# A change to a kernel

A Trainium2 kernel in raw Bass. Each change is traced through the code before it is run; then its result is given, and at the end why.

## The inputs

From the reference program:

~~~python
kernel_name = 'mk_flamingo_gated_d2_seqx_r4_77de40'
~~~

The reference program's inputs, by name, type and shape:

~~~text
x: float32 [128, 128, 256]
ctx_1024: float32 [128, 128, 256]
mask_Bx1x1xS2_ik0: int32 [128, 1, 1, 128]
g_xattn: float32 [2]
g_ffn: float32 [2]
L0_xattn_Wq: float32 [256, 256]
L0_xattn_bq: float32 [256]
L0_xattn_Wk: float32 [256, 256]
L0_xattn_bk: float32 [256]
L0_xattn_Wv: float32 [256, 256]
L0_xattn_bv: float32 [256]
L0_xattn_Wo: float32 [256, 256]
L0_xattn_bo: float32 [256]
L0_ffn_Wr: float32 [256, 8]
L0_ffn_W1: float32 [8, 256, 1024]
L0_ffn_W2: float32 [8, 1024, 256]
L1_xattn_Wq: float32 [256, 256]
L1_xattn_bq: float32 [256]
L1_xattn_Wk: float32 [256, 256]
L1_xattn_bk: float32 [256]
L1_xattn_Wv: float32 [256, 256]
L1_xattn_bv: float32 [256]
L1_xattn_Wo: float32 [256, 256]
L1_xattn_bo: float32 [256]
L1_ffn_W_fc: float32 [1024, 256]
L1_ffn_ln_w: float32 [1024]
L1_ffn_ln_b: float32 [1024]
L1_ffn_W_proj: float32 [256, 1024]
~~~

## The kernel

This version passes the check below. Parts that the changes do not touch are left out, as marked.

~~~python
from contextlib import ExitStack
import numpy as np
import concourse.bass as bass
from concourse import mybir
F32 = mybir.dt.float32
BF16 = mybir.dt.bfloat16
I32 = mybir.dt.int32
U32 = mybir.dt.uint32
ALU = mybir.AluOpType
ACT = mybir.ActivationFunctionType
AX = mybir.AxisListType
P = 128
D = 256
DC = D // P
H = 16
DH = D // H
NB = H // 2
ROWS = 3 * DH
E = 8
# ... lines 20 to 25 left out
def steps(eng, n):
# ... lines 27 to 29 left out
    if n > 4:
        with eng.Fori(0, (n - 4) // (2 * pairs)) as j:
# ... lines 32 to 36 left out
def first(b, k):
    return isinstance(b, int) and b < k
def last(b, n, k):
    return isinstance(b, int) and b >= n - k
def quads(eng, n):
    for r in range(4):
        yield r, r, 0
    if n > 8:
        with eng.Fori(1, n // 4 - 1) as j:
# ... lines 46 to 49 left out
def octets(eng, n):
    for r in range(8):
        yield r, r, 0
    with eng.Fori(1, n // 8 - 1) as j:
# ... lines 54 to 60 left out
    K.signals.append(nc.alloc_semaphore(name=name))
# ... lines 62 to 65 left out
    K.signals = []
def setup(nc, ctx, K):
    def sb(name, shape, dt=F32):
        return ctx.enter_context(nc.sbuf_tensor(name, shape, dt))
    def sem(name):
        return ctx.enter_context(nc.semaphore(name))
    n = K.n
    K.xres = sb("xres", [P, n * D])
    K.ident = sb("ident", [P, P])
    K.ones = sb("ones", [P, P])
    K.gates = sb("gates", [P, 4])
    K.ln2 = sb("ln2", [P, n, 2])
    K.slot = sb("slot", [P, n], U32)
    K.read = sb("read", [P, n], U32)
    K.wexp = sb("wexp", [P, n])
    K.wself = sb("wself", [P, n])
    K.half = sb("half", [P, 1])
# ... lines 83 to 85 left out
    K.passed = sem("passed")
    with nc.Block() as block:
        @block.gpsimd
        def _(pool):
# ... lines 90 to 92 left out
            pool.memset(K.half[:, :], -0.5).then_inc(made, 1)
# ... lines 94 to 102 left out
            act.wait_ge(loaded, 32)
            act.activation(K.gates[:, :], K.gates[:, :], ACT.Tanh).then_inc(gated, 1)
            act.wait_ge(gated, 1)
def transpose_square(pe, bank, rows, ident):
    for ki in range(DC):
        for ko in range(DC):
# ... lines 109 to 122 stand in the diff
class Batch:
    def __init__(self, r, j, off):
        k = r + off
        self.b = 4 * j + k
        self.half = k % 2
        self.pair = 2 * j + k // 2
        self.buf = (k // 2) % 2
        self.quad = j + k // 4
def cross_attention(nc, ctx, K):
    def sb(name, shape, dt=F32):
        return ctx.enter_context(nc.sbuf_tensor("a_" + name, shape, dt))
    def psum(name, cols=512):
        return ctx.enter_context(nc.psum_tensor("a_" + name, [P, cols], F32))
    def sem(name):
        return new_signal(nc, K, "a_" + name)
    n = K.n
# ... lines 139 to 148 left out
    identb = sb("identb", [P, P], BF16)
# ... lines 150 to 154 left out
    vz = sb("vz", [P, 4, H, 2 * DH])
    onesz = sb("onesz", [P, 2, 2 * DH])
    sbank, stbank = psum("s", 1024), psum("st", 1024)
    pvbank, fbank, qkbank, obank = psum("pv"), psum("f"), psum("qk"), psum("o")
    with ExitStack() as prep, nc.Block() as block:
# ... lines 160 to 178 left out
        banks = [pvbank, fbank, qkbank, obank]
# ... lines 180 to 226 left out
        def _(dve):
# ... lines 228 to 233 left out
            dve.tensor_copy(identb[:, :], K.ident[:, :]).then_inc(w_ready, 1)
# ... lines 235 to 245 left out
            dve.scalar_tensor_tensor(wq[:, 1].rearrange("p c d -> p (c d)"), banks[0][:, :], scale,
                                     wq[:, 0].rearrange("p c d -> p (c d)"), ALU.mult, ALU.subtract).then_inc(w_ready, 1)
            for i, w in ((1, wk), (2, wv)):
                dve.tensor_tensor(w[:, 1].rearrange("p c d -> p (c d)"), banks[i][:, :],
                                  w[:, 0].rearrange("p c d -> p (c d)"), ALU.subtract).then_inc(w_ready, 1)
# ... lines 251 to 254 left out
            for i in range(3):
                dve.wait_ge(piece, 2 * i + 1)
                dve.tensor_copy(pieces[:, i, :], rest[:, i, :]).then_inc(piece, 1)
                if i < 2:
                    dve.wait_ge(piece, 2 * i + 2)
                    dve.tensor_tensor(rest[:, i + 1, :], rest[:, i, :], pieces[:, i, :], ALU.subtract
# ... lines 261 to 275 left out
    negm = sb("negm", [P, 2, NB])
    parts = sb("parts", [P, 2, 2, NB], BF16)
    nm = sb("nm", [2 * H, P], BF16)
    coT = sb("coT", [P, D])
    t = sb("t", [P, D])
    tT = sb("tT", [P, D])
# ... lines 282 to 288 stand in the diff
    wrote_first, wrote_second, wrote_low = sem("high_written"), sem("high_written_again"), sem("low_written")
    bn1, mv1s, ve1s, rs1s, sh1s, xhs = (sem(x) for x in ("bn1", "mv1", "ve1", "rs1", "shift1", "xhat"))
    tin, xhi, xlo, pj, sh, sl = (sem(x) for x in ("in_mm", "in_high", "in_low", "proj_mm", "proj_high", "proj_low"))
    smm, maxs, ngm, nhi, nlo, nms = (sem(x) for x in ("score_mm", "max", "neg_mm", "neg_high", "neg_low", "neg"))
    stmm, exps, vmm, vzs, pvs, rds, cos = (sem(x) for x in (
        "scoreT_mm", "exp", "v_mm", "v", "pv_mm", "rden", "co"))
    ymm, xress, bn2, mv2s, ve2s, rs2s, ln2s = (sem(x) for x in ("y_mm", "xres", "bn2", "mv2", "ve2", "rs2", "ln2"))
    sh2s = sem("shift2")
    ts, ttm, tts, lgm, lgs = (sem(x) for x in ("t", "tT_mm", "tT", "logit_mm", "logit"))
    READS, NEGS = 5, 3
    def row(b):
        return K.xres[:, bass.ds(b * D, D)]
    def norm(b, i):
        return K.ln2[:, bass.ds(b, 1), i:i + 1].rearrange("p a c -> p (a c)")
    def projection(s, r, j):
        which = (r + 1) % 2
        return which, Batch(r, j, 5 - which)
    SECOND, LOW = (1, 2), (2, 1)
    def image(which, at, i):
        return K.stacked[which, bass.ds(at.pair, 1), :, i * DH:(i + 1) * DH, :].rearrange(
# ... lines 309 to 311 left out
    with nc.Block() as block:
        @block.sync
        def _(sp):
            def write_stage(s, which, at):
                sp.wait_ge(sh, s + 6)
                sp.sem_inc(K.passed, 1)
                sp.dma_start(image(which, at, SECOND[which]), staged(0)).then_inc(wrote_second, 16)
                sp.wait_ge(sl, s + 6)
                sp.sem_inc(K.passed, 1)
                sp.dma_start(image(which, at, LOW[which]), staged(1)).then_inc(wrote_low, 16)
            def read_masks(at):
                if not first(at.pair, 2):
                    sp.wait_ge(stmm, 4 * at.pair - 4)
                    sp.sem_inc(K.passed, 1)
                sp.dma_start(kst[ROWS:ROWS + 65:64, at.buf, :, :],
                             bass.AP(tensor=K.mask_rows.tensor, offset=at.pair * PT, ap=[[0, 2], [0, NB], [1, PT]])
                             ).then_inc(stl[at.buf], 16)
            def read_stacks(s, at):
                sp.wait_ge(wrote_first, 16 * (s + 4))
                sp.sem_inc(K.passed, 1)
                sp.wait_ge(wrote_second, 16 * (s + 4))
                sp.sem_inc(K.passed, 1)
                sp.wait_ge(wrote_low, 16 * (s + 4))
                sp.sem_inc(K.passed, 1)
                for which, stack in enumerate((qst, kst)):
                    for tt in range(2):
                        source = K.stacked[which, bass.ds(at.pair, 1), tt, :, :]
                        sp.dma_start(stack[64 * tt:64 * tt + ROWS, at.buf, :, :].rearrange("r b k -> r (b k)"),
                                     source.rearrange("o r x -> (o r) x")).then_inc(stl[at.buf], 16)
            def drop_mask(at):
                sp.wait_ge(smm, 2 * at.b + 2)
                sp.dma_start(kst[ROWS:ROWS + 65:64, at.buf, :, at.half * P:(at.half + 1) * P], zrow[:, :, :]
                             ).then_inc(negd[at.half], 16)
            def place_max(at):
                sp.wait_ge(nms, at.b + 1)
                for tt in range(2):
# ... lines 348 to 359 stand in the diff
            for s, r, j in slots(sp, n):
                which, at = projection(s, r, j)
                if inside(s, n):
                    place_max(Batch(r, j, 0))
# ... lines 364 to 369 stand in the diff
                    drop_mask(Batch(r, j, 1))
                if inside(at.b, n):
                    write_stage(s, which, at)
            sp.wait_ge(zeroed, 16 * n)
        @block.gpsimd
        def _(pool):
            def front(b):
                pool.wait_ge(mv1s, b + 1)
                pool.sem_inc(K.passed, 1)
# ... lines 379 to 382 left out
                pool.tensor_tensor(rs1[:, :], ve1[:, :], K.half[:, :], ALU.pow).then_inc(rs1s, 1)
                pool.wait_ge(rs1s, b + 1)
                pool.sem_inc(K.passed, 1)
                pool.tensor_scalar(sh1[:, :], mv1[:, 0:1], rs1[:, 0:1], -1.0, ALU.mult, ALU.mult).then_inc(sh1s, 1)
            def after(b):
                pool.wait_ge(mv2s, b + 1)
                pool.sem_inc(K.passed, 1)
                pool.tensor_scalar(ve2[:, :], mv2[:, 1:2], LN_EPS, 1.0, ALU.add, ALU.mult).then_inc(ve2s, 1)
                pool.wait_ge(ve2s, b + 1)
                if not first(b, 1):
                    pool.wait_ge(ts, b)
                pool.tensor_tensor(rs2[:, :], ve2[:, :], K.half[:, :], ALU.pow).then_inc(rs2s, 1)
                pool.wait_ge(rs2s, b + 1)
                pool.sem_inc(K.passed, 1)
# ... lines 397 to 407 stand in the diff
            def scores(at, u):
                if u == 0:
                    pe.wait_ge(stl[at.buf], 16 * READS * (at.quad + 1))
                if not first(at.b, 1) or u:
                    pe.wait_ge(maxs, 2 * at.b + u)
                for i in range(NB // 2):
                    for tt in range(2):
                        rows = slice(64 * tt, 64 * tt + ROWS + 1)
                        cols = slice(at.half * P, (at.half + 1) * P)
                        blk = u * (NB // 2) + i
                        mm = pe.matmul(sbank[:, tt * 512 + i * P:tt * 512 + (i + 1) * P], qst[rows, at.buf, blk, cols],
                                       kst[rows, at.buf, blk, cols], start=True, stop=True)
                mm.then_inc(smm, 1)
            def scores_turned(at, u):
                if u == 0:
                    pe.wait_ge(negd[at.half], 16 * NEGS * (at.pair + 1))
                if not first(at.b, 1) or u:
                    pe.wait_ge(exps, 2 * at.b + u)
                for i in range(NB // 2):
                    for tt in range(2):
                        rows = slice(64 * tt, 64 * tt + ROWS + 3)
                        cols = slice(at.half * P, (at.half + 1) * P)
                        blk = u * (NB // 2) + i
                        mm = pe.matmul(stbank[:, tt * 512 + i * P:tt * 512 + (i + 1) * P], kst[rows, at.buf, blk, cols],
                                       qst[rows, at.buf, blk, cols], start=True, stop=True)
                mm.then_inc(stmm, 1)
            def project_v(s, r, at):
                pe.wait_ge(xlo, at.b + 1)
                if not first(s - 2, 0):
                    pe.wait_ge(xress, s - 1)
                elif not first(at.b, 1):
                    pe.wait_ge(vzs, at.b)
                k = 0
                for xp, wp in ((0, 0), (0, 1), (1, 0)):
                    for c in range(DC):
                        mm = pe.matmul(obank[:, 0:D], xT[:, at.buf, 1, xp, c, at.half * P:(at.half + 1) * P],
                                       wv[:, wp, c, :], start=k == 0, stop=k == 5)
                        k += 1
# ... lines 446 to 454 stand in the diff
                    pe.transpose(fbank[:, c * P:(c + 1) * P], xhat[:, c * P:(c + 1) * P], K.ident[:, :])
                for c in range(DC):
# ... lines 457 to 465 stand in the diff
                for tt in range(2):
                    for i in range(NB // 2):
                        h = u * NB + 2 * i + tt
                        pe.matmul(pvbank[32 * i:32 * i + 32, u * P:(u + 1) * P], vz[:, buf, h, :],
                                  pT[:, u, tt, i, :], start=tt == 0, stop=tt == 1)
                for tt in range(2):
                    for i in range(NB // 2):
                        mm = pe.matmul(pvbank[32 * i:32 * i + 32, D + u * P:D + (u + 1) * P], onesz[:, tt, :],
                                       pT[:, u, tt, i, :], start=tt == 0, stop=tt == 1)
                mm.then_inc(pvs, 1)
            def turn_t(s, b):
# ... lines 477 to 484 stand in the diff
                    mm = pe.transpose(fbank[:, c * P:(c + 1) * P], t[:, c * P:(c + 1) * P], K.ident[:, :])
                mm.then_inc(ttm, 1)
            def project(s, which, at):
                pe.wait_ge(xlo, at.b + 2)
                if not first(s + 5, 1):
                    pe.wait_ge(sl, s + 5)
                w = (wq, wk)[which]
                for m in range(DC):
                    k = 0
                    for wp, xp in ((0, 0), (0, 1), (1, 0)):
                        for c in range(DC):
                            mm = pe.matmul(qkbank[:, m * PT:(m + 1) * PT], w[:, wp, c, m * P:(m + 1) * P],
                                           xT[:, at.buf, which, xp, c, :], start=k == 0, stop=k == 5)
                            k += 1
                mm.then_inc(pj, 1)
            def route(b):
                pe.wait_ge(tts, b + 1)
                for c in range(DC):
                    mm = pe.matmul(fbank[:, D:D + E], tT[:, c * P:(c + 1) * P], wr[:, c, :],
                                   start=c == 0, stop=c == DC - 1)
                mm.then_inc(lgm, 1)
            def out_project(s, b):
                pe.wait_ge(cos, b + 1)
                pe.wait_ge(vzs, min(s + AHEAD_V + 1, n) if isinstance(s, int) else s + AHEAD_V + 1)
                if not first(b, 1):
                    pe.wait_ge(xress, b)
                pe.matmul(obank[:, 0:D], ones3[:, :], brow[:, :], start=True, stop=False)
# ... lines 512 to 538 stand in the diff
                    turn_t(s, s - 2)
                if inside(at.b, n):
                    project(s, which, at)
                if inside(s, n):
                    scores_turned(Batch(r, j, 0), 0)
                if inside(s - 2, n):
# ... lines 545 to 559 stand in the diff
                    act.wait_ge(pvs, 2 * b + u - 1)
                act.sem_inc(K.passed, 1)
                act.activation(pT[:, u].rearrange("p t i k -> p (t i k)"), stbank[:, :], ACT.Exp,
                               bias=maddT[:, bass.ds(b, 1)]).then_inc(exps, 1)
            def v_out(at, buf):
                act.wait_ge(vmm, at.b + 1)
                if not first(at.b, 4):
                    act.wait_ge(pvs, 2 * at.b - 6)
                to = vz[:, buf].rearrange("p (b t) e -> p b (t e)", t=2).rearrange("p b (x d) -> p b x d", d=DH)
                act.activation(to[:, :, 0:4:3, :], obank[:, 0:D].rearrange("p (b t d) -> p b t d", t=2, d=DH), ACT.Copy
                               ).then_inc(vzs, 1)
            def inputs_high(at):
                act.wait_ge(tin, at.b + 1)
                act.activation(xT[:, at.buf, :, 0, :, at.half * P:(at.half + 1) * P],
                               fbank[:, :].rearrange("p (s c k) -> p s c k", s=2, c=DC), ACT.Copy).then_inc(xhi, 1)
            def normalise_in(b):
                act.wait_ge(sh1s, b + 1)
                if not first(b, 1):
                    act.wait_ge(tin, b)
                act.sem_inc(K.passed, 1)
                act.activation(xhat[:, :], row(b), ACT.Identity, bias=sh1[:, 0:1], scale=rs1[:, 0:1]).then_inc(xhs, 1)
            def t_out(b):
# ... lines 582 to 584 left out
                act.activation(tT[:, :], fbank[:, 0:D], ACT.Copy).then_inc(tts, 1)
            def normalise_out(b):
# ... lines 587 to 589 left out
                act.sem_inc(K.passed, 1)
                act.activation(t[:, :], row(b), ACT.Identity, bias=sh2[:, 0:1], scale=rs2[:, 0:1]).then_inc(ts, 1)
# ... lines 592 to 600 left out
                    cp = act.activation(stg[:, 0, m, :], qkbank[:, m * PT:(m + 1) * PT], ACT.Identity,
                                        bias=bias[:, which, m:m + 1])
                cp.then_inc(sh, 1)
            for s, r, j in slots(act, n):
                which, at = projection(s, r, j)
                if inside(s, n):
# ... lines 607 to 616 stand in the diff
                if inside(at.b, n):
                    project_high(s, which)
                if inside(s, n):
                    exponents(s, 0)
                if inside(at.b, n):
                    write_first(s, which, at)
                if inside(s + AHEAD_STATS, n):
                    normalise_in(s + AHEAD_STATS)
        @block.vector
        def _(dve):
# ... lines 627 to 665 stand in the diff
                dve.wait_ge(pvs, 2 * b + 2)
                if not first(b, 1):
                    dve.wait_ge(ymm, b)
                dve.reciprocal(coT[:, :], pvbank[:, D:2 * D]).then_inc(rds, 1)
                dve.wait_ge(rds, b + 1)
                dve.tensor_tensor(coT[:, :], pvbank[:, 0:D], coT[:, :], ALU.mult).then_inc(cos, 1)
            def logits_out(b):
                dve.wait_ge(lgm, b + 1)
                dve.tensor_copy(K.logits[:, bass.ds(b, 1), :].rearrange("p a e -> p (a e)"), fbank[:, D:D + E]
                                ).then_inc(lgs, 1)
            def project_low(s, which):
# ... lines 677 to 679 left out
                for m in range(DC):
                    ins = dve.scalar_tensor_tensor(stg[:, 1, m, :], qkbank[:, m * PT:(m + 1) * PT],
                                                   bias[:, which, m:m + 1], stg[:, 0, m, :], ALU.add, ALU.subtract)
                ins.then_inc(sl, 1)
            for s, r, j in slots(dve, n):
                which, at = projection(s, r, j)
                if inside(s - 2, n):
# ... lines 687 to 692 stand in the diff
                    inputs_low(Batch(r, j, AHEAD_TURN))
                if inside(s - 1, n):
# ... lines 695 to 701 stand in the diff
                    project_low(s, which)
            dve.wait_ge(lgs, n)
def assign_slots(nc, ctx, K):
    n = K.n
    ne = n * E
    def sb(name, shape, dt=F32):
        return ctx.enter_context(nc.sbuf_tensor("b_" + name, shape, dt))
    def sem(name):
        return new_signal(nc, K, "b_" + name)
# ... lines 711 to 736 left out
    with nc.Block() as block:
# ... lines 738 to 762 left out
        def _(dve):
# ... lines 764 to 774 left out
            dve.tensor_tensor(ex[:, :, :], lg, over_experts(top[:, :]), ALU.subtract).then_inc(shifted, 1)
# ... lines 776 to 792 left out
            link(dve.tensor_tensor(run[:, :, :], run[:, :, :], tot[:, :, :], ALU.subtract))
# ... lines 794 to 807 left out
            link(dve.tensor_tensor(slotf[:, :], slotf[:, :], spare[:, :], ALU.subtract))
# ... lines 809 to 819 left out
    K.staging = sb("staging", [P, FC * D])
    K.w1 = sb("w1", [P, 2, 2, DC * FF], BF16)
    K.w2 = sb("w2", [P, 2, 2, FC * D], BF16)
def load_w1(eng, K, e, to, loaded):
    eng.dma_start(to[:, :].rearrange("p (c f) -> p c f", c=DC),
                  K.W1[bass.ds(e, 1)].rearrange("a (c p) f -> p (a c) f", p=P)).then_inc(loaded, 16)
def load_w2(eng, K, e, to, loaded):
    eng.dma_start(to[:, :].rearrange("p (c d) -> p c d", c=FC),
                  K.W2[bass.ds(e, 1)].rearrange("a (c p) d -> p (a c) d", p=P)).then_inc(loaded, 16)
# ... lines 829 to 831 left out
    K.wf = sb("wf", [P, DC, FF], BF16)
    K.wp = sb("wp", [P, FC, D], BF16)
    K.lnw_col = sb("lnw", [P, FC])
    K.u1, K.gu2 = sb("u1", [P, D]), sb("gu2", [P, D])
def dispatch(nc, ctx, K):
# ... lines 837 to 839 left out
    def sem(name):
        return new_signal(nc, K, "c_" + name)
    t = sb("t", [P, D])
    halves = sb("halves", [P, 8, 2, D], BF16)
    at = sb("at", [P, 8], U32)
# ... lines 845 to 858 left out
    with nc.Block() as block:
        @block.scalar
        def _(act):
            act.wait_ge(shifted, 1)
            for b, p, h in octets(act, n):
                if not first(b, 8):
                    act.wait_ge(sent[p], 16 * h)
                act.activation(at[:, p:p + 1], K.slot[:, bass.ds(b, 1)], ACT.Copy).then_inc(named, 1)
                act.activation(halves[:, p, 0, :], K.xres[:, bass.ds(b * D, D)], ACT.Identity,
                               bias=shift[:, bass.ds(b, 1)],
                               scale=K.ln2[:, bass.ds(b, 1), 1:2].rearrange("p a c -> p (a c)")
                               ).then_inc(highs, 1)
        @block.gpsimd
        def _(pool):
            for b, p, h in octets(pool, n):
                pool.wait_ge(named, b + 1)
                pool.wait_ge(lows_done, b + 1)
                pool.sem_inc(K.passed, 1)
                pool.indirect_dma_start(
                    out=K.parts[:, :], out_offset=bass.IndirectOffsetOnAxis(ap=at[:, p:p + 1], axis=0),
# ... lines 879 to 914 left out
        def _(dve):
# ... lines 916 to 920 left out
            def lows(b0, b1):
                for b in range(b0, b1):
# ... lines 923 to 928 left out
                    dve.tensor_tensor(halves[:, b % 8, 1, :], t[:, :], halves[:, b % 8, 0, :], ALU.subtract
# ... lines 930 to 943 left out
            for k in range(2):
                link(dve.tensor_scalar(low[:, :], raw[k][:, :], nthr[:, k:k + 1], None, ALU.is_lt))
                lows(16 + 8 * k, 20 + 8 * k)
                link(dve.scalar_tensor_tensor(raw[k][:, :], raw[k][:, :], thr[:, k:k + 1], low[:, :],
                                              ALU.is_gt, ALU.subtract))
                lows(20 + 8 * k, 24 + 8 * k)
            dve.sem_inc(tern, 2)
# ... lines 951 to 969 left out
            for i, w in enumerate((K.w1, K.w2)):
# ... lines 971 to 973 left out
                dve.tensor_tensor(w[:, 0, 1, :], raw[i][:, :], w[:, 0, 0, :], ALU.subtract).then_inc(wsplit, 1)
# ... lines 975 to 981 left out
def experts(nc, ctx, K):
# ... lines 983 to 990 left out
    def sem(name):
        return new_signal(nc, K, "d_" + name)
# ... lines 993 to 1002 left out
    def groups(eng):
        with eng.Fori(0, E // 2) as j:
            for i in range(2 * ng):
                yield 2 * ng * j + i, i, j
    with nc.Block() as block:
        @block.sync
        def _(sp):
            def rows_turned(q, p):
                for part in range(2):
                    for c in range(DC):
                        at = part * D + c * P
                        sp.dma_start(tT[:, p, part, c, :], K.parts[bass.ds(q * G, G), at:at + P], transpose=True
# ... lines 1015 to 1017 left out
            with sp.Fori(1, E * ng // 2) as k:
# ... lines 1019 to 1022 left out
        def _(pool):
            def split(e, ep, free):
                for i, (load, w) in enumerate(((load_w1, w1), (load_w2, w2))):
                    pool.sem_inc(K.passed, 1)
# ... lines 1027 to 1030 left out
                    pool.sem_inc(K.passed, 1)
                    pool.tensor_copy(w[:, ep, 0, :], staging[:, :]).then_inc(wc, 1)
                    pool.wait_ge(wc, 2 * e - 1 + i)
                    pool.tensor_tensor(w[:, ep, 1, :], staging[:, :], w[:, ep, 0, :], ALU.subtract
                                       ).then_inc(wsplit, 1)
                    pool.wait_ge(wsplit, 2 * e + 1 + i)
            pool.sem_inc(wsplit, 2)
# ... lines 1038 to 1042 left out
        def _(pe):
# ... lines 1044 to 1064 left out
            pe.sem_inc(used, RING)
# ... lines 1066 to 1076 left out
        def _(act):
            act.sem_inc(ysa, 1)
            act.sem_inc(stored, 16)
# ... lines 1080 to 1095 left out
        def _(dve):
            dve.sem_inc(hl, 2)
            dve.sem_inc(ysd, 1)
            for q, i, j in groups(dve):
                for f in range(FC):
                    dve.wait_ge(hh, q * FC + f + 1)
                    dve.scalar_tensor_tensor(hT[:, f % RING, 1, :], hb[f % 2][:, 0:G], 0.0, hT[:, f % RING, 0, :],
                                             ALU.max, ALU.subtract).then_inc(hl, 1)
# ... lines 1104 to 1108 left out
def combine_and_correlate(nc, ctx, K):
# ... lines 1110 to 1115 left out
    def sem(name):
        return new_signal(nc, K, "e_" + name)
# ... lines 1118 to 1123 left out
    with ExitStack() as prep, nc.Block() as block:
# ... lines 1125 to 1130 left out
        parts, placed = sem("parts"), sem("parts_placed")
        @block.sync
        def _(sp):
# ... lines 1134 to 1138 left out
            sp.wait_ge(parts, 6)
# ... lines 1140 to 1164 left out
        def _(dve):
# ... lines 1166 to 1175 left out
            dve.tensor_scalar(rest[:, 0, D:DX], banks[7][0:1, 0:1], float(P), None, ALU.mult).then_inc(parts, 1)
            for i in range(3):
                dve.wait_ge(parts, 2 * i + 1)
                dve.tensor_copy(part[:, i, :], rest[:, i, :]).then_inc(parts, 1)
                if i < 2:
                    dve.wait_ge(parts, 2 * i + 2)
                    dve.tensor_tensor(rest[:, i + 1, :], rest[:, i, :], part[:, i, :], ALU.subtract
                                      ).then_inc(parts, 1)
# ... lines 1184 to 1187 left out
    at = sb("at", [P, AHEAD], U32)
# ... lines 1189 to 1200 left out
    ctl = [sem("ctx0"), sem("ctx1")]
# ... lines 1202 to 1206 left out
    with nc.Block() as block:
# ... lines 1208 to 1215 left out
        def _(pool):
            def gather(b, r):
# ... lines 1218 to 1220 left out
                pool.sem_inc(K.passed, 1)
                pool.indirect_dma_start(
                    out=eo[:, r, :], out_offset=None, in_=K.eout[:, :],
                    in_offset=bass.IndirectOffsetOnAxis(ap=at[:, r:r + 1], axis=0)).then_inc(got[r], 16)
            def deviation(b, p):
# ... lines 1226 to 1228 left out
                pool.sem_inc(K.passed, 1)
# ... lines 1230 to 1233 left out
                pool.tensor_tensor(rs[:, p:p + 1], ve[:, :], K.half[:, :], ALU.pow).then_inc(rss, 1)
# ... lines 1235 to 1269 left out
        def _(act):
            def weigh(b, r, h):
                act.wait_ge(got[r], 16 * h + 16)
                if not first(b, 2):
                    act.wait_ge(xs, b - 1)
                act.activation(u[:, r % 2, :], eo[:, r, :], ACT.Identity, bias=shift[:, bass.ds(b, 1)],
                               scale=K.wexp[:, bass.ds(b, 1)]).then_inc(us, 1)
# ... lines 1277 to 1280 left out
            for b, r, h in quads(act, n):
# ... lines 1282 to 1287 left out
                act.activation(cf[:, p, 0:D], cb[p][:, 0:D], ACT.Copy).then_inc(cfs, 1)
# ... lines 1289 to 1291 left out
                act.activation(xfT[:, :], xb[p][:, 0:D], ACT.Copy).then_inc(xfs, 1)
        @block.vector
        def _(dve):
            def row_of(b):
                return K.xres[:, bass.ds(b * D, D)]
            def name_row(b, r):
                dve.tensor_copy(at[:, r:r + 1], K.read[:, bass.ds(b, 1)]).then_inc(ats, 1)
# ... lines 1299 to 1302 left out
            def stats(b):
# ... lines 1304 to 1306 left out
                dve.sem_inc(K.passed, 1)
                dve.bn_stats(st[:, :], row_of(b)).then_inc(bn, 1)
            def aggregate(b, p):
# ... lines 1310 to 1313 left out
                dve.sem_inc(K.passed, 1)
                dve.bn_aggr(mv[:, p, :], st[:, :]).then_inc(mvs, 1)
            def normalise(b, p):
# ... lines 1317 to 1319 left out
                dve.tensor_scalar(xh[:, p, :], row_of(b), mv[:, p, 0:1], rs[:, p:p + 1],
                                  ALU.subtract, ALU.mult).then_inc(xhs, 1)
# ... lines 1322 to 1328 left out
            def keep_sum(b):
                dve.wait_ge(prods, b + 1)
                dve.tensor_copy(K.spec[:, bass.ds(b, 1)], pc[:, :]).then_inc(ps, 1)
# ... lines 1332 to 1367 left out
    def sem(name):
        return new_signal(nc, K, "f_" + name)
# ... lines 1370 to 1418 left out
def delayed_values(nc, ctx, K):
# ... lines 1420 to 1423 left out
    def sem(name):
        return new_signal(nc, K, "g_" + name)
# ... lines 1426 to 1473 left out
    ld = [sem(f"ld{r}") for r in range(4)]
    amm, aTs, ymm, pre, xs = (sem(x) for x in ("a_mm", "aT", "y_mm", "preadded", "x"))
    circ = K.circ
    with nc.Block() as block:
        @block.sync
        def _(sp):
            for b, r, h in quads(sp, n):
                if not first(b, 4):
                    sp.wait_ge(amm, b - 3)
                sp.dma_start(cin[:, r, :], K.ctx[bass.ds(b, 1)].rearrange("a p d -> p (a d)")
                             ).then_inc(ld[r], 16)
                sp.dma_start(ci[:, r, :], bass.AP(tensor=circ.tensor, offset=b * 2 * P + 1, ap=[[1, P], [1, P]])
                             ).then_inc(ld[r], 16)
        @block.gpsimd
        def _(pool):
            for b, p, h in steps(pool, n):
                row = K.xres[:, bass.ds(b * D, D)]
                pool.tensor_tensor(row, row, gbias[:, :], ALU.add).then_inc(pre, 1)
        @block.tensor
        def _(pe):
# ... lines 1494 to 1501 left out
            for b, r, h in quads(pe, n):
                p = r % 2
                pe.wait_ge(ld[r], 32 * h + 32)
# ... lines 1505 to 1524 left out
        def _(dve):
            for b, p, h in steps(dve, n):
                dve.wait_ge(ymm, b + 1)
                dve.wait_ge(pre, b + 1)
                row = K.xres[:, bass.ds(b * D, D)]
                dve.scalar_tensor_tensor(row, ybank[p][:, 0:D], g, row, ALU.mult, ALU.add).then_inc(xs, 1)
            dve.wait_ge(xs, n)
def ternary_ffn(nc, ctx, K):
# ... lines 1533 to 1542 left out
    def sem(name):
        return new_signal(nc, K, "h_" + name)
# ... lines 1545 to 1571 left out
    with nc.Block() as block:
# ... lines 1573 to 1638 left out
        def _(act):
            def high(q):
# ... lines 1641 to 1643 left out
                act.activation(xp[:, :, 0, :], xh[:, :, :], ACT.Copy).then_inc(th, 1)
# ... lines 1645 to 1661 left out
            def sum_out(q):
# ... lines 1663 to 1665 left out
                act.activation(s12[:, :], sbank[:, :], ACT.Copy).then_inc(s12s, 1)
# ... lines 1667 to 1682 left out
        def _(pool):
            half4 = K.half[:, 0:1].broadcast_to([P, SC])
            def deviation(q):
                pool.wait_ge(mvs, SC * (q + 1))
                pool.sem_inc(K.passed, 1)
# ... lines 1688 to 1692 left out
            def deviation2(q):
                pool.wait_ge(vars_, q + 1)
                pool.sem_inc(K.passed, 1)
# ... lines 1696 to 1723 left out
        def _(sp):
            def keep(q):
                sp.wait_ge(th, q + 1)
                sp.sem_inc(K.passed, 1)
                sp.wait_ge(tl, q + 1)
                sp.sem_inc(K.passed, 1)
                sp.dma_start(K.parts[bass.ds(q * G, G), :].rearrange("(s p) d -> p s d", p=P),
                             xp[:, :, :, :].rearrange("p s a d -> p s (a d)")).then_inc(kept, 16)
            def turn(q, p):
                sp.wait_ge(kept, 16 * (q + 1))
                sp.sem_inc(K.passed, 1)
                if not first(q, 2):
                    sp.wait_ge(hmm, (q - 1) * FC)
                sp.sem_inc(K.passed, 1)
# ... lines 1738 to 1751 left out
        def _(dve):
            def row(q, s):
                return K.xres[:, bass.ds((q * SC + s) * D, D)]
            def stats(q):
                for s in range(SC):
                    dve.sem_inc(K.passed, 1)
                    dve.bn_stats(st[:, s, :], row(q, s)).then_inc(bns, 1)
                if not first(q, 1):
                    dve.wait_ge(ves, q)
                for s in range(SC):
                    dve.wait_ge(bns, SC * q + s + 1)
                    dve.sem_inc(K.passed, 1)
# ... lines 1764 to 1772 left out
            def low_part(q):
# ... lines 1774 to 1776 left out
                dve.tensor_tensor(xp[:, :, 1, :], xh[:, :, :], xp[:, :, 0, :], ALU.subtract).then_inc(tl, 1)
            def chunk(q, f):
                dve.wait_ge(hh, q * FC + f + 1)
                dve.scalar_tensor_tensor(hT[:, f % RH, 1, :], hf[:, f, :], lnw[:, f:f + 1],
                                         hT[:, f % RH, 0, :], ALU.mult, ALU.subtract).then_inc(hl, 1)
# ... lines 1782 to 1784 left out
            def moments(q):
                dve.wait_ge(sum_mm, q + 1)
                dve.tensor_scalar(m12[:, :].rearrange("p (k s) -> p k s", k=2),
                                  sbank[:, 0:2 * SC].rearrange("p (s k) -> p k s", k=2), 1.0 / FF, None, ALU.mult
                                  ).then_inc(m12s, 1)
                dve.wait_ge(m12s, q + 1)
                dve.tensor_tensor(msq[:, :], m12[:, 0:SC], m12[:, 0:SC], ALU.mult).then_inc(msqs, 1)
                dve.wait_ge(msqs, q + 1)
                dve.tensor_tensor(var[:, :], m12[:, SC:2 * SC], msq[:, :], ALU.subtract).then_inc(vars_, 1)
# ... lines 1794 to 1840 left out
def build(nc, K):
    K.stacked = nc.dram_tensor("stacked", (2, K.n // 2, 2, ROWS, NB * 2 * P), BF16, kind="Internal").ap()
    K.mask_rows = nc.dram_tensor("mask_rows", (K.n // 2, 2 * P), BF16, kind="Internal").ap()
    K.parts = nc.dram_tensor("parts", (E * K.cap + K.n * P, 2 * D), BF16, kind="Internal").ap()
# ... lines 1845 to 1863 left out
        K.spec = ctx.enter_context(nc.sbuf_tensor("spec", [P, K.n], F32))
# ... lines 1865 to 1900 left out
def _program(nc, arrays, n, cap):
    K = Kernel()
    K.n, K.cap = n, cap
    K.group = max(g for g in (128, 256, 384, 512) if cap % g == 0)
    K.signals = []
    def given(*names):
        return [nc.dram_tensor(name, arrays[name].shape, mybir.dt.from_np(arrays[name].dtype),
                               kind="ExternalInput").ap() for name in names]
    K.x, K.ctx, K.mask, K.g_xattn, K.g_ffn = given("x", "ctx", "mask", "g_xattn", "g_ffn")
    K.Wq0, K.Wk0, K.Wv0, K.Wo0 = given("Wq0", "Wk0", "Wv0", "Wo0")
    K.bq0, K.bk0, K.bv0, K.bo0 = given("bq0", "bk0", "bv0", "bo0")
    K.Wr, K.W1, K.W2 = given("Wr", "W1", "W2")
    K.Wq1, K.Wk1, K.Wv1, K.Wo1 = given("Wq1", "Wk1", "Wv1", "Wo1")
    K.bq1, K.bk1, K.bv1, K.bo1 = given("bq1", "bk1", "bv1", "bo1")
    K.Wfc, K.lnw, K.lnb, K.Wpr = given("Wfc", "lnw", "lnb", "Wpr")
    K.dft, K.idft, K.mask_parts = given("dft", "idft", "mask_parts")
    K.rank, K.start, K.spare = given("rank", "start", "spare")
    K.out = nc.dram_tensor("out", (n, P, D), F32, kind="ExternalOutput").ap()
    K.disp = nc.dram_tensor("disp", (E * cap + n * P, D), F32, kind="Internal").ap()
    K.eout = nc.dram_tensor("eout", (E * cap, D), F32, kind="Internal").ap()
    K.circ = nc.dram_tensor("circ", (n, 2 * P), F32, kind="Internal").ap()
# ... lines 1922 to 1932 left out
~~~

## The check

Each version is built for the chip and then run in the instruction-level simulator with its race detector on. The run must end, and the outputs must be finite and agree with the reference within bounds. A version can fail by a data race, a semaphore race, a deadlock, NaN or inf, wrong values, a read of memory that it has not written, or a refusal by the build. The simulator fills memory that was never written with NaN and refuses most reads of bytes that still belong to an earlier tile.

## Change 1, to the kernel above

~~~diff
--- before.py
+++ after.py
@@ -109,14 +109,14 @@
             mm = pe.transpose(bank[:, ki * D + ko * P:ki * D + (ko + 1) * P],
                               rows[:, ko, ki * P:(ki + 1) * P], ident[:, :])
     return mm
-AHEAD_LOAD, AHEAD_STATS, AHEAD_TURN, AHEAD_V = 8, 7, 6, 2
+AHEAD_ROW, AHEAD_LOAD, AHEAD_STATS, AHEAD_TURN, AHEAD_V = 9, 8, 7, 6, 2
 def slots(eng, n):
-    for s in range(-AHEAD_LOAD, 4):
+    for s in range(-AHEAD_ROW, 4):
         yield s, s % 4, s // 4
-    with eng.Fori(1, n // 4 - 2) as j:
+    with eng.Fori(1, n // 4 - 3) as j:
         for r in range(4):
             yield 4 * j + r, r, j
-    for s in range(n - 8, n + 2):
+    for s in range(n - 12, n + 2):
         yield s, s % 4, s // 4
 def inside(b, n):
     return not isinstance(b, int) or 0 <= b < n
@@ -282,7 +282,8 @@
     st1, st2 = sb("st1", [P, 6]), sb("st2", [P, 6])
     mv1, mv2, ve1, ve2 = sb("mv1", [P, 2]), sb("mv2", [P, 2]), sb("ve1", [P, 1]), sb("ve2", [P, 1])
     rs1, sh1, rs2, sh2 = sb("rs1", [P, 1]), sb("sh1", [P, 1]), sb("rs2", [P, 1]), sb("sh2", [P, 1])
-    ld = [sem("ld0"), sem("ld1")]
+    rowl = [sem("row0"), sem("row1")]
+    ctxl = [sem("ctx0"), sem("ctx1")]
     stl = [sem("stack0"), sem("stack1")]
     negd = [sem("neg0"), sem("neg1")]
     zeroed = sem("zeroed")
@@ -348,12 +349,13 @@
                     base = 64 * tt + ROWS + 1
                     sp.dma_start(qst[base:base + 2, at.buf, :, at.half * P:(at.half + 1) * P],
                                   nm[tt * H:(tt + 1) * H, :]).then_inc(negd[at.half], 16)
+            def load_row(at):
+                sp.dma_start(row(at.b), K.x[bass.ds(at.b, 1)].rearrange("a p d -> p (a d)")).then_inc(rowl[at.half], 16)
             def load(at):
                 if not first(at.b, 2):
                     sp.wait_ge(tin, at.b - 1)
-                sp.dma_start(row(at.b), K.x[bass.ds(at.b, 1)].rearrange("a p d -> p (a d)")).then_inc(ld[at.half], 16)
                 sp.dma_start(cin[:, at.half, :], K.ctx[bass.ds(at.b, 1)].rearrange("a p d -> p (a d)")
-                             ).then_inc(ld[at.half], 16)
+                             ).then_inc(ctxl[at.half], 16)
                 zr = E * K.cap // n
                 sp.dma_start(K.parts[bass.ds(at.b * zr, zr), :].rearrange("r d -> (r d)").rearrange("(p k) -> p k", p=P),
                              zeros[:, :]).then_inc(zeroed, 16)
@@ -364,6 +366,8 @@
                 if r % 2 == 0 and inside(s + 2, n):
                     read_masks(Batch(r, j, 2))
                     read_stacks(s, Batch(r, j, 2))
+                if inside(s + AHEAD_ROW, n):
+                    load_row(Batch(r, j, AHEAD_ROW))
                 if inside(s + AHEAD_LOAD, n):
                     load(Batch(r, j, AHEAD_LOAD))
                 if inside(s + 1, n):
@@ -397,11 +401,20 @@
                 pool.tensor_scalar(sh2[:, :], mv2[:, 0:1], rs2[:, 0:1], -1.0, ALU.mult, ALU.mult).then_inc(sh2s, 1)
                 pool.tensor_copy(norm(b, 0), mv2[:, 0:1]).then_inc(ln2s, 1)
                 pool.tensor_copy(norm(b, 1), rs2[:, :]).then_inc(ln2s, 1)
+            def max_parts(b):
+                pool.wait_ge(maxs, 2 * b + 2)
+                if not first(b, 1):
+                    pool.wait_ge(ngm, b)
+                pool.tensor_copy(parts[:, :, 0, :], negm[:, :, :]).then_inc(nhi, 1)
+                pool.wait_ge(nhi, b + 1)
+                pool.tensor_tensor(parts[:, :, 1, :], negm[:, :, :], parts[:, :, 0, :], ALU.subtract).then_inc(nlo, 1)
             for s, r, j in slots(pool, n):
                 if inside(s - 2, n):
                     after(s - 2)
                 if inside(s + AHEAD_STATS, n):
                     front(s + AHEAD_STATS)
+                if inside(s + 1, n):
+                    max_parts(s + 1)
             pool.wait_ge(ln2s, 2 * n)
         @block.tensor
         def _(pe):
@@ -446,9 +459,9 @@
                 mm.then_inc(vmm, 1)
             def turn_inputs(s, at):
                 pe.wait_ge(xhs, at.b + 1)
-                pe.wait_ge(ld[at.half], 32 * (at.pair + 1))
-                if not first(s, 0):
-                    pe.wait_ge(nms, s + 1)
+                pe.wait_ge(ctxl[at.half], 16 * (at.pair + 1))
+                if not first(s, 3):
+                    pe.wait_ge(lgs, s - 2)
                 elif not first(at.b, 1):
                     pe.wait_ge(xlo, at.b)
                 for c in range(DC):
@@ -457,9 +470,11 @@
                     mm = pe.transpose(fbank[:, D + c * P:D + (c + 1) * P], cin[:, at.half, c * P:(c + 1) * P],
                                       K.ident[:, :])
                 mm.then_inc(tin, 1)
-            def weigh(at, u, buf):
+            def weigh(s, at, u, buf):
                 pe.wait_ge(exps, 2 * at.b + u + 1)
                 if u == 0:
+                    if inside(s, n):
+                        pe.wait_ge(nms, s + 1)
                     pe.wait_ge(vzs, at.b + 1)
                     if not first(at.b, 1):
                         pe.wait_ge(cos, at.b)
@@ -477,8 +492,6 @@
                 pe.wait_ge(ts, b + 1)
                 if inside(s + AHEAD_TURN, n):
                     pe.wait_ge(xlo, s + AHEAD_TURN + 1)
-                elif inside(s, n):
-                    pe.wait_ge(nms, s + 1)
                 else:
                     pe.wait_ge(lgs, b)
                 for c in range(DC):
@@ -512,27 +525,29 @@
                 for c in range(DC):
                     mm = pe.matmul(obank[:, 0:D], coT[:, c * P:(c + 1) * P], wo[:, c, :], start=False, stop=c == DC - 1)
                 mm.then_inc(ymm, 1)
-            def turn_max(s, b):
+            def turn_max(b):
                 pe.wait_ge(nlo, b + 1)
-                if inside(s - 2, n):
-                    pe.wait_ge(lgs, s - 1)
-                else:
-                    pe.wait_ge(xlo, s + AHEAD_TURN + 1)
-                pe.matmul(fbank[0:2 * H, 0:P], parts[:, :, :, :].rearrange("p t l b -> p (t l b)"), identb[:, :],
+                if not first(b, 2):
+                    pe.wait_ge(cos, b - 1)
+                elif not first(b, 1):
+                    pe.wait_ge(nms, b)
+                pe.matmul(pvbank[0:2 * H, 0:P], parts[:, :, :, :].rearrange("p t l b -> p (t l b)"), identb[:, :],
                           start=True, stop=True).then_inc(ngm, 1)
             for s, r, j in slots(pe, n):
                 which, at = projection(s, r, j)
                 if inside(s - 1, n):
                     scores_turned(Batch(r, j, -1), 1)
+                if inside(s, n):
+                    turn_max(s)
+                if inside(s + AHEAD_TURN, n):
+                    turn_inputs(s, Batch(r, j, AHEAD_TURN))
                 if inside(s + AHEAD_V, n):
                     project_v(s, r, Batch(r, j, AHEAD_V))
-                if inside(s + AHEAD_TURN, n):
-                    turn_inputs(s, Batch(r, j, AHEAD_TURN))
                 if inside(s + 1, n):
                     scores(Batch(r, j, 1), 0)
                 if inside(s - 1, n):
-                    weigh(Batch(r, j, -1), 0, (r - 1) % 4)
-                    weigh(Batch(r, j, -1), 1, (r - 1) % 4)
+                    weigh(s, Batch(r, j, -1), 0, (r - 1) % 4)
+                    weigh(s, Batch(r, j, -1), 1, (r - 1) % 4)
                 if inside(s + 1, n):
                     scores(Batch(r, j, 1), 1)
                 if inside(s - 2, n):
@@ -545,15 +560,13 @@
                     route(s - 2)
                 if inside(s - 1, n):
                     out_project(s, s - 1)
-                if inside(s + 1, n):
-                    turn_max(s, s + 1)
         @block.scalar
         def _(act):
             def max_out(at):
                 act.wait_ge(ngm, at.b + 1)
                 if not first(at.b, 1):
                     act.wait_ge(negd[1 - at.half], 16 * NEGS * (at.pair if at.half == 0 else at.pair + 1))
-                act.activation(nm[:, :], fbank[0:2 * H, 0:P], ACT.Copy).then_inc(nms, 1)
+                act.activation(nm[:, :], pvbank[0:2 * H, 0:P], ACT.Copy).then_inc(nms, 1)
             def exponents(b, u):
                 act.wait_ge(stmm, 2 * b + u + 1)
                 if not first(b, 1):
@@ -607,10 +620,10 @@
                     max_out(Batch(r, j, 0))
                 if inside(s - 1, n):
                     exponents(s - 1, 1)
+                if inside(s + AHEAD_TURN, n):
+                    inputs_high(Batch(r, j, AHEAD_TURN))
                 if inside(s + AHEAD_V, n):
                     v_out(Batch(r, j, AHEAD_V), (r + AHEAD_V) % 4)
-                if inside(s + AHEAD_TURN, n):
-                    inputs_high(Batch(r, j, AHEAD_TURN))
                 if inside(s - 2, n):
                     normalise_out(s - 2)
                     t_out(s - 2)
@@ -627,39 +640,37 @@
             def residual(b):
                 dve.wait_ge(ymm, b + 1)
                 dve.scalar_tensor_tensor(row(b), obank[:, 0:D], g, row(b), ALU.mult, ALU.add).then_inc(xress, 1)
+            def stats_out(b):
                 dve.wait_ge(xress, b + 1)
+                dve.sem_inc(K.passed, 1)
+                dve.bn_stats(st2[:, :], row(b)).then_inc(bn2, 1)
+            def moments_out(b):
+                dve.wait_ge(bn2, b + 1)
                 if not first(b, 1):
                     dve.wait_ge(ln2s, 2 * b)
-                dve.sem_inc(K.passed, 1)
-                dve.bn_stats(st2[:, :], row(b)).then_inc(bn2, 1)
-                dve.wait_ge(bn2, b + 1)
                 dve.sem_inc(K.passed, 1)
                 dve.bn_aggr(mv2[:, :], st2[:, :]).then_inc(mv2s, 1)
             def unit_max(b, u):
                 dve.wait_ge(smm, 2 * b + u + 1)
+                if u == 0 and not first(b, 1):
+                    dve.wait_ge(nlo, b)
                 half = NB // 2
                 dve.tensor_reduce(negm[:, :, u * half:(u + 1) * half],
                                   sbank[:, :].rearrange("p (t i k) -> p t i k", t=2, i=half), AX.X, ALU.max, negate=True
                                   ).then_inc(maxs, 1)
-            def max_parts(b):
-                dve.wait_ge(maxs, 2 * b + 2)
-                if not first(b, 1):
-                    dve.wait_ge(ngm, b)
-                dve.tensor_copy(parts[:, :, 0, :], negm[:, :, :]).then_inc(nhi, 1)
-                dve.wait_ge(nhi, b + 1)
-                dve.tensor_tensor(parts[:, :, 1, :], negm[:, :, :], parts[:, :, 0, :], ALU.subtract).then_inc(nlo, 1)
             def inputs_low(at):
                 dve.wait_ge(xhi, at.b + 1)
                 cols = slice(at.half * P, (at.half + 1) * P)
                 dve.tensor_tensor(xT[:, at.buf, :, 1, :, cols], fbank[:, :].rearrange("p (s c k) -> p s c k", s=2, c=DC),
                                   xT[:, at.buf, :, 0, :, cols], ALU.subtract).then_inc(xlo, 1)
             def stats(at):
-                dve.wait_ge(ld[at.half], 32 * (at.pair + 1))
-                if not first(at.b, 1):
-                    dve.wait_ge(sh1s, at.b)
+                dve.wait_ge(rowl[at.half], 16 * (at.pair + 1))
                 dve.sem_inc(K.passed, 1)
                 dve.bn_stats(st1[:, :], row(at.b)).then_inc(bn1, 1)
-                dve.wait_ge(bn1, at.b + 1)
+            def moments(b):
+                dve.wait_ge(bn1, b + 1)
+                if not first(b, 1):
+                    dve.wait_ge(sh1s, b)
                 dve.sem_inc(K.passed, 1)
                 dve.bn_aggr(mv1[:, :], st1[:, :]).then_inc(mv1s, 1)
             def context(b):
@@ -687,6 +698,12 @@
                     residual(s - 2)
                 if inside(s + AHEAD_STATS, n):
                     stats(Batch(r, j, AHEAD_STATS))
+                if inside(s - 2, n):
+                    stats_out(s - 2)
+                if inside(s + AHEAD_STATS, n):
+                    moments(s + AHEAD_STATS)
+                if inside(s - 2, n):
+                    moments_out(s - 2)
                 if inside(s + 1, n):
                     unit_max(s + 1, 0)
                 if inside(s + AHEAD_TURN, n):
@@ -695,7 +712,6 @@
                     context(s - 1)
                 if inside(s + 1, n):
                     unit_max(s + 1, 1)
-                    max_parts(s + 1)
                 if inside(s - 2, n):
                     logits_out(s - 2)
                 if inside(at.b, n):
~~~

### Trace

1. Hunks in order.
- `slots`: starts at -9, loop to `n//4-3`, tail from n-12.
- `ld` becomes `rowl` and `ctxl`.
- SP: `load_row` (xres, `rowl`), and `load` keeps cin on `ctxl`.
- SP loop: `load_row` at s+9.
- Pool: gains `max_parts` (negm, parts, nhi, nlo).
- PE `turn_inputs`: waits ctxl, then `lgs` or `xlo`. `weigh`: waits `nms`. `turn_t`: loses an `nms` branch.
- PE `turn_max`: fbank to pvbank, moved from slot s-1 to slot s. `turn_inputs` moves ahead of `project_v`.
- ACT: `max_out` reads pvbank. `inputs_high` moves ahead of `v_out`.
- DVE: stats split into `stats`/`moments` and `stats_out`/`moments_out` (st1, mv1, st2, mv2). `unit_max` waits `nlo`, and `max_parts` leaves.

2. Slots. The old loop ended at s = 4(n/4-3)+3 = n-9, then n-8. The new one ends at n-13, then n-12. The largest symbolic row is n-13+9 = n-4, in range. At s=-9, r=3 and j=-3, so `Batch(3,-3,9)` has k=12, b=0, half 0, pair 0. Indices close.

3. `rowl`. Load 0 is issued at s=-9 and load 2 at s=-7, both on `rowl[0]`. `load(0)` and `load(1)` carry no wait, so both row loads can be in flight while `stats(0)` waits for 16. The Trainium skill's DMA page warns that two DMAs in flight on one semaphore can satisfy a wait early. In steady state, `load_row(s+9)` follows `tin >= s+6` from slot s-1, and none of the waits ahead of it covers row s+7, which may still be outstanding. This is a possible semaphore fault. `wrote_second` is similar: the wait for 16*(s+4) at slot s comes after slot s-1 issued write number s+5. That version passes, so the checker may accept one queue's DMAs sharing a count. This stays open as a risk.

4. cin. `load(b)` still waits `tin >= b-1`, so batch b-2 has been turned before its half is refilled. `turn_inputs` waits `ctxl` for 16*(pair+1). The row reaches PE through xhs, which follows stats. Closed.

5. `max_parts` on Pool. Operands negm and parts are SBUF, so the PSUM ban does not apply. negm is complete at `maxs >= 2b+2`. parts is free at `ngm >= b`, and the copy is waited for through `nhi`. DVE rewrites negm only after `nlo >= b`. Closed for data.

6. pvbank. At slot s, `turn_max(s)` waits `cos >= s-1`, meaning context(s-2) has read the bank. b=0 follows the prep block, and b=1 waits `nms >= 1`, before weigh(0), which comes later in slot 1. `weigh` of s-1 waits `nms >= s+1`, so ACT has finished `max_out(s)`. At s=n no maximum exists and the condition skips. No overlap of PE with ACT or DVE. Closed.

7. fbank. `turn_inputs` at s=3 waits `lgs >= 1`, so route(0) from slot 2 has been read. At s=2 it waits `xlo >= 8`. In a middle slot, `lgs >= s-2` covers route(s-3), and that slot's `turn_t` had waited for the previous xlo. `turn_t` waits `xlo >= s+7`, or in the tail `lgs >= b`. Closed.

8. DVE statistics. Does `bn_stats` for b overwrite st1 while `bn_aggr` for b-1 reads it? Both are on VectorE, whose queue is strict FIFO, and the Trainium skill's VectorE page says an unheld follow-on op may start earlier than the pipeline flush. Instructions with their own waits (`unit_max`, `inputs_low`) stand between them, and the writer comes later in the stream. No read-after-write is exposed: `bn1` and `bn2` are waited before the aggregates. mv1 waits `sh1s`, mv2 waits `ln2s`. No failure is established here.

9. Cycles. `unit_max(s+1,0)` on DVE slot s needs nlo from Pool slot s-1. That needs maxs from DVE slot s-1 and ngm(s-1) from PE slot s-1. PE slot s `turn_max(s)` needs the nlo of Pool slot s-1. `max_out(s)` comes first on ACT slot s. `project_v` needs `xress >= s-1`, from residual(s-2) at the head of DVE slot s, whose ymm is from PE slot s-1. No printed dependency returns to a later slot.

10. The swap of `turn_inputs` and `project_v` concerns xT. Does batch s+6 share storage with s+2? `self.buf = (k // 2) % 2`, `self.half = k % 2`. At s=-2, r=2, j=-1: offset 2 gives k=4, b=0, buf 0, half 0. Offset 6 gives k=8, b=4, buf 0, half 0. At r=0, j=1 (s=4): k=2 gives b=6, buf 1, half 0, and k=6 gives b=10, buf 1, half 0. Same bytes every time.

11. The reader is `pe.matmul(obank[:, 0:D], xT[:, at.buf, 1, xp, c, ...]` for batch s+2. The writer is `act.activation(xT[:, at.buf, :, 0, :, ...]` for batch s+6, covering source index 1 and part 0. It waits only `act.wait_ge(tin, at.b + 1)`.
 In the old order, `project_v(s+2)` was issued before the transposes that raise tin. The Trainium skill's TensorE page says matmuls complete in program order, so tin proved the read finished. Now tin for s+6 rises before `project_v(s+2)` begins.

12. Could another wait order them? ACT formerly ran `v_out(s+2)`, waiting `vmm`, before `inputs_high(s+6)`, and that line has also moved behind. What precedes `inputs_high` on ACT is `max_out(s)` and `exponents(s-1,1)`. Their waits ngm and stmm come from PE work before `turn_inputs`. At s=-2 neither is active. The `xlo` wait in `project_v(0)` requires only batch 0, so it does not hold off batch 4. Nothing orders read and write.

13. Consequence at s=-2: PE raises tin to 5, then starts six matmuls reading batch 0's context parts, while ACT may write batch 4's high parts over them. In steady state `project_v` additionally waits `xress >= s-1`, which can widen the window. DVE `inputs_low(s+6)`, waiting only xhi, can overwrite part 1 as well. The conflict repeats in every slot where both batches exist.

14. Ranking. The xT write-after-read conflict is present on every schedule as an unordered pair, first at s=-2. The shared `rowl` count arises earlier, at s=-7, but the same form of shared count in `wrote_second` makes its detection uncertain. Wrong values would be a later symptom of the xT overwrite. The forecast is a data race on xT between `inputs_high` and `project_v`.

Verdict before the run: it fails with a data race (chance of passing: 5 in 100).

### Result

The version failed with a semaphore race.

~~~text
SemaphoreRace: DVE (I-4794) waits for semaphore $114 a_row0 >= 16, which can be met by SP (I-213) (incremented it to 16) and also by SP (I-217) (incremented it to 32): on hardware the wait may pass after either.
~~~

## Trying a fix

Step 3 found it: SP (I-213) and SP (I-217), likely loads 0 and 2, raise a_row0 to 16 and 32 while DVE (I-4794) waits for 16. Each load must follow `stats` of two batches earlier, on both halves. Steps 10 to 13's xT overwrite needs a `vmm` wait.

~~~diff
--- before.py
+++ after.py
@@ -351,4 +351,6 @@
                                   nm[tt * H:(tt + 1) * H, :]).then_inc(negd[at.half], 16)
             def load_row(at):
+                if not first(at.b, 2):
+                    sp.wait_ge(bn1, at.b - 1)
                 sp.dma_start(row(at.b), K.x[bass.ds(at.b, 1)].rearrange("a p d -> p (a d)")).then_inc(rowl[at.half], 16)
             def load(at):
@@ -583,4 +585,6 @@
                                ).then_inc(vzs, 1)
             def inputs_high(at):
+                if not first(at.b, 4):
+                    act.wait_ge(vmm, at.b - 3)
                 act.wait_ge(tin, at.b + 1)
                 act.activation(xT[:, at.buf, :, 0, :, at.half * P:(at.half + 1) * P],
~~~

`bn1 >= b - 1` puts row load b after the wait for load b-2. `vmm >= b - 3` puts both xT writes after the read of batch b-4, since `inputs_low` follows `xhi`. The risk is a new cycle: SP slot s needs the head of DVE slot s, and ACT slot s needs `project_v` of PE slot s, which rests on earlier slots. None shows in the printed lines. A fault in left-out lines, or in the unguarded reuse of st1 and st2, could still appear. Chance of passing: 82 in 100.

The patched version failed with a data race.

~~~text
RaceCondition: Single-core race (core 0)
WRITE(a_st1) without proper synchronization with prior op READ(a_st1) which is DVE instruction #27, but this WRITE is only synchronized with DVE instructions through #26.
Prior Instruction I-4832 : DVE BNStatsAggregate out=[dt.float32@a_mv1_set:[[2, 128], [1, 2]]] in=[dt.float32@a_st1_set:[[6, 128], [1, 6]]]  update:S[a_mv1]++1
Current Instruction I-4835 : DVE BNStats out=[dt.float32@a_st1_set:[[6, 128], [1, 6]]] in=[dt.float32@xres_set+256:[[32768, 128], [1, 256]]]  update:S[a_bn1]++1
~~~

### A second try, on top of the first

The first fault is gone and one that it hid now shows: the run got past `a_row0`, and no xT race is named. DVE's BNStatsAggregate I-4832, instruction #27, reads `st1`; BNStats I-4835 rewrites it while ordered with DVE only through #26, the statistics that `moments` waits for as `bn1`. Step 8 and the first forecast left this reuse open. Before the change, `stats` waited `sh1s >= b` ahead of `bn_stats`, which covered the aggregate of b-1. The split moved that wait into `moments`, behind the write. `stats_out` has the same slip: `ln2s` moved behind the write of `st2`. A repair has to order each write after the previous aggregate. Waiting on `mv1s` and `mv2s`, which the aggregates raise, does this and leaves the split and Pool's later waits in place.

~~~diff
--- before.py
+++ after.py
@@ -646,4 +646,6 @@
                 dve.scalar_tensor_tensor(row(b), obank[:, 0:D], g, row(b), ALU.mult, ALU.add).then_inc(xress, 1)
             def stats_out(b):
+                if not first(b, 1):
+                    dve.wait_ge(mv2s, b)
                 dve.wait_ge(xress, b + 1)
                 dve.sem_inc(K.passed, 1)
@@ -670,4 +672,6 @@
             def stats(at):
                 dve.wait_ge(rowl[at.half], 16 * (at.pair + 1))
+                if not first(at.b, 1):
+                    dve.wait_ge(mv1s, at.b)
                 dve.sem_inc(K.passed, 1)
                 dve.bn_stats(st1[:, :], row(at.b)).then_inc(bn1, 1)
~~~

Aggregate b-1 raises its semaphore to b, so `mv1s >= b` and `mv2s >= b` place each `bn_stats` after the read of the statistics it replaces. Both increments come from earlier DVE instructions, so the waits cannot close a cycle, and batch 0 skips them. The remaining risk is another same-engine reuse that lost its wait in the split or in the move of `max_parts`; the printed `negm`, `parts`, `mv1` and `mv2` each keep one. Chance of passing: 84 in 100.

The patched version passed the check.

The run confirms that no fault is left that the check finds; the patched version was not run on a chip. It cures the row count and the `st1` reuse. The `vmm` and `mv2s` waits were never tested alone. The reuse of `st2` seems to have been ordered already, so "unguarded reuse" and "the same slip" fit only `st1`: `turn_t` of batch b-1 waits for `ts` before `out_project` of batch b raises the `ymm` that `residual` waits for ahead of `stats_out`. That `ts` should follow Pool's `mv2s` wait, through a wait of `normalise_out` in lines left out. "Each load must follow" is stricter than the rule: load b may instead wait until load b-2 has landed, and with four semaphores, taken by batch modulo 4, `load`'s `tin` wait would be enough. Given up: SP now waits for DVE's `stats`, and `inputs_high` waits for `project_v`.

## Why change 1 failed

An increment that a wait did not count is safe when it is ordered after that wait, or after the increments that the wait counted. The earlier kernel had the same parity scheme on `ld`, but its row load stood behind `sp.wait_ge(tin, at.b - 1)`. For batch 2 that is `tin >= 1`, which follows `xhs` and therefore `stats` of batch 0.

The DMA page that step 3 names agrees: engines finish independently, and two DMAs in flight on one semaphore can fill a count before the first has landed. A chip could read a partly stale row 0 (not run).

For the second fault the rule is that queue order on VectorE does not satisfy this check: here the `bn_stats` write over `st1`, which the earlier aggregate reads, needs an explicit drain or a wait that can pass only after that instruction has completed, directly or through other engines, as the old `sh1s` wait did through Pool. That a chip would overwrite `st1` before the aggregate has read it is not shown; the run shows only that the check does not accept the order.

The trace in hindsight. Step 3 found the fault at the right slots, then discounted it: "the checker may accept one queue's DMAs sharing a count". The support was `wrote_second`, taken as also having two writes in flight. That was not checked. `stg[:, 0, m, :]` is one buffer, so its rewrite likely waits for the earlier write; those waits are left out. The comparison that was printed is the old `load`, whose `tin` wait guarded the row DMA.

Step 14 therefore ranked xT first, although it placed the shared count earlier. The xT conflict of steps 10 to 13 does follow from the code, but no run reported it. The patched version does not have it: `act.wait_ge(vmm, at.b - 3)` orders the read first.

Step 8 raised the right question about `st1` and is false for the first slots in saying that other instructions stand between. It also took the writer's later place in the stream for enough. At s=-6 `stats` of batch 1 directly follows `moments` of batch 0, with no wait for that `bn_aggr` to finish reading `st1`. The second run reported this reuse as a data race.

To carry over. When a DMA is moved out from behind a wait, check for each semaphore whether a DMA that a consumer's wait does not count can raise it while one that the wait counts is still in flight. Being on one issuing queue does not make a shared count safe. When a wait moves behind a write, check which earlier read it was holding that write back from, even on the same engine.
